# A change to a kernel

A Trainium2 kernel in Tile for eight cores. Each change is traced through the code before it is run; then its result is given, and at the end why.

## The inputs

From the reference program:

~~~python
kernel_name = 'mk_seq_postln_d1_jaxref_r4_28171b'
~~~

The reference program's inputs, by name, type and shape, before any split over the cores:

~~~text
L0_attn_x: bfloat16 [8, 512, 512]
L0_attn_W: bfloat16 [512, 512]
L0_attn_target_W: bfloat16 [512, 512]
L0_attn_delta_W: bfloat16 [512, 512]
L0_ffn_W_syn: bfloat16 [2048, 512]
L0_ffn_b_syn: bfloat16 [2048]
L0_ffn_W_out: bfloat16 [512, 2048]
L0_ffn_b_out: bfloat16 [512]
L0_ffn_gamma: bfloat16 [512]
L0_ffn_beta: bfloat16 [512]
~~~

## The kernel

This version passes the check below.

~~~python
from concourse import mybir
import concourse.bass as bass
from concourse.masks import make_identity
ALU = mybir.AluOpType
AF = mybir.ActivationFunctionType
AX = mybir.AxisListType
ET = mybir.EngineType
f16 = mybir.dt.float16
bf16 = mybir.dt.bfloat16
f32 = mybir.dt.float32
i32 = mybir.dt.int32
i16 = mybir.dt.int16
ALL = [list(range(8))]
NSYN = 2048
CENTER = 199.5
LT_INIT = -(NSYN - CENTER)
EPS = 1e-5
ZQ = 1.2965
SLOPE = 1.0 / 352.6
SPAN = 32.0
DZ = 480
def input_shard_spec():
    r = ("core_a", "core_b", "hbm")
    return {
        "L0_attn_x": (r, None, None),
        "L0_attn_W": (r, None),
        "L0_attn_delta_W": (r, None),
        "L0_ffn_W_syn": (r, None),
        "L0_ffn_W_out": (None, r),
        "L0_ffn_b_syn": (r,),
    }
class Plan:
    LAT = 0.13
    def __init__(self):
        self.ops = []
        self.writer = {}
        self.readers = {}
    def add(self, eng, dur, fn, r=(), w=(), pri=0.0, after=0.0):
        i = len(self.ops)
        deps = set()
        for k in r:
            if k in self.writer:
                deps.add(self.writer[k])
            self.readers.setdefault(k, []).append(i)
        for k in w:
            if k in self.writer:
                deps.add(self.writer[k])
            deps.update(self.readers.get(k, ()))
            self.writer[k] = i
            self.readers[k] = []
        deps.discard(i)
        self.ops.append(dict(eng=eng, dur=dur, fn=fn, deps=deps, pri=pri, after=after))
    def order(self):
        n = len(self.ops)
        done, start, need = [None] * n, [None] * n, [0] * n
        users = [[] for _ in range(n)]
        ready = {}
        for i, o in enumerate(self.ops):
            need[i] = len(o["deps"])
            for d in o["deps"]:
                users[d].append(i)
            if not need[i]:
                ready[i] = 0.0
        free, seq = {}, []
        while ready:
            best = None
            t = 1e30
            at = {}
            for i, rdy in ready.items():
                at[i] = max(rdy, free.get(self.ops[i]["eng"], 0.0))
                key = (at[i], self.ops[i]["pri"], i)
                if best is None or key < best:
                    best = key
            t, eng = best[0], self.ops[best[2]]["eng"]
            _, s, i = min((self.ops[c]["pri"], at[c], c) for c in ready if self.ops[c]["eng"] == eng and at[c] <= t + 0.05)
            o = self.ops[i]
            free[eng] = s + o["dur"]
            done[i], start[i] = s + o["dur"] + o["after"], s
            del ready[i]
            seq.append(i)
            for u in users[i]:
                need[u] -= 1
                if not need[u]:
                    ready[u] = max(done[d] + self.LAT for d in self.ops[u]["deps"])
        self.start, self.done, self.seq = start, done, seq
        return seq
    def emit(self, fill):
        seq = self.order()
        last = 0.0
        for i in seq:
            o = self.ops[i]
            if o["eng"] == PEE:
                fill(last, self.start[i], i)
                last = self.start[i] + o["dur"]
            if o["fn"] is not None:
                o["fn"]()
DVE, ACT, POOL, PEE, SP = "DVE", "ACT", "POOL", "PE", "SP"
MM = 0.263
TR = 0.066
CFG = {'priA': [-27.9, -25.28, -2.83, -2.79], 'priC': [-4.59, -6.29, -0.34, -2.03, -4.52, -2.32, -4.65, -3.67], 'priZ': [-6.39, -5.01, -5.05, -0.55, 0.11, -2.88, -3.77, -0.08], 'pri': [-0.63, -0.83, 0.92, 4.59], 'cnt': ['DADDD', 'AADAD', 'ADAAD', 'AADAD'], 'y': ['POOL', 'DVE', 'POOL', 'POOL'], 'hid': [('DVE', 'POOL'), ('POOL', 'DVE'), ('DVE', 'DVE'), ('DVE', 'DVE')], 'ev': [('ACT', 'ACT'), ('ACT', 'ACT'), ('ACT', 'ACT'), ('ACT', 'ACT')], 'ln': ['ACT', 'ACT', 'DVE', 'DVE'], 'fix': 1.4}
def kernel(tc, ins, outs):
    nc = tc.nc
    V, S, G, PE = nc.vector, nc.scalar, nc.gpsimd, nc.tensor
    x, W, dW = ins["L0_attn_x"], ins["L0_attn_W"], ins["L0_attn_delta_W"]
    Wsyn, Wout = ins["L0_ffn_W_syn"], ins["L0_ffn_W_out"]
    bsyn, bout = ins["L0_ffn_b_syn"], ins["L0_ffn_b_out"]
    gamma, beta = ins["L0_ffn_gamma"], ins["L0_ffn_beta"]
    out = outs[0]
    P = Plan()
    add = P.add
    with (
        tc.tile_pool(name="cst", bufs=1) as cst,
        tc.tile_pool(name="ps", bufs=1, space=bass.MemoryType.PSUM) as psp,
    ):
        def sb(name, shape, dt):
            return cst.tile(shape, dt, name=name)
        totS = sb("totS", [128, 8, 2], f32)
        totO = sb("totO", [128, 8, 2], f32)
        ST = sb("ST", [128, 8, 4, 64], f16)
        WS = [sb(f"WS{j}", [128, 8, 4, 64], f16) for j in range(4)]
        WO = sb("WO", [128, 8, 2, 512], f16)
        og = [sb(f"og{t}", [128, 8, 512], bf16) for t in range(4)]
        fl4 = lambda a: a[:].rearrange("p r a b -> p r (a b)")
        shared = [totS[:], totO[:], fl4(ST), fl4(WO)] + [fl4(w) for w in WS] + [o[:] for o in og]
        sname = ["totS", "totO", "ST", "WO", "WS0", "WS1", "WS2", "WS3", "og0", "og1", "og2", "og3"]
        pzb = [psp.tile([128, 2, 512], f32, name=f"pz{i}") for i in range(2)]
        ptb = [psp.tile([128, 1024], f16, name=f"pt{i}") for i in range(2)]
        pob = [psp.tile([128, 512], f32, name=f"po{i}") for i in range(2)]
        with (
            tc.manual_schedule(engines={ET.PE, ET.Activation, ET.DVE, ET.Pool}),
            tc.collective(replica_groups=ALL, shared_outs=shared, sems=12) as cc,
        ):
            sems = list(cc.sems)
            def gather(i, src, skey, us, pri):
                def f():
                    inc = cc.remote_dma_broadcast_einops(shared[i], src, remote_sem=sems[i], repeat="R p f -> S p R f")
                    cc.wait_inc(sems[i], inc, acquire=[shared[i]])
                add(POOL, 0.06, f, r=[skey], w=["trig" + sname[i]], pri=pri, after=0.4)
                add("DMA", us, None, r=["trig" + sname[i]], w=[sname[i]], pri=pri, after=1.3)
            def load(name, shape, dt, src, us, pri, view=None, r=(), eng=ACT):
                t = sb(name, shape, dt) if shape else None
                dst = t[:] if view is None else (view(t) if shape else view)
                q = nc.sync if eng == SP else nc.scalar
                add(eng, 0.1 if eng == SP else 0.4, lambda: q.dma_start(out=dst, in_=src), r=r, w=["ld" + name], pri=pri, after=0.9)
                add("DMA", us, None, r=["ld" + name], w=[name], pri=pri, after=0.9)
                return t
            ws = load("ws", [128, 2, 512], bf16, Wsyn[:, :].rearrange("(j p) d -> p j d", p=128), 0.8, -82, eng=SP)
            wa = load("wa", [64, 512], bf16, W[:, :], 0.2, -80, eng=SP)
            wd = load("wd", [64, 512], bf16, dW[:, :], 0.2, -79, eng=SP)
            xs = sb("xs", [128, 4, 512], bf16)
            xv = x[0, :, :].rearrange("(t p) i -> p t i", p=128)
            load("xs0", None, None, xv[:, 0:2, :], 0.8, -77, xs[:, 0:2, :], eng=SP)
            bcol = load("bcol", [128, 2], bf16, bsyn[:].rearrange("(j p) -> p j", p=128), 0.1, -76, eng=SP)
            def late_loads():
                load("xs1", None, None, xv[:, 2:4, :], 0.8, -29.5, xs[:, 2:4, :], r=["partSb"])
                wo = load("wo", [128, 4, 256], bf16, Wout[:, :].rearrange("(k p) n -> p k n", p=128), 0.8, -29.4, r=["partSb"])
                return wo
            def last_loads():
                bor = load("bor", [1, 512], bf16, bout[:].unsqueeze(0), 0.02, -2, r=["sq0"])
                gam = load("gam", [128, 512], bf16, gamma[:].unsqueeze(0).broadcast_to([128, 512]), 0.4, -2, r=["sq0"])
                bet = load("bet", [128, 512], bf16, beta[:].unsqueeze(0).broadcast_to([128, 512]), 0.4, -2, r=["sq0"])
                return bor, gam, bet
            idh = sb("idh", [128, 128], f16)
            idb = sb("idb", [128, 128], bf16)
            ones1 = sb("ones1", [1, 128], bf16)
            onesf = sb("onesf", [128, 128], f32)
            iot = sb("iot", [128, 8], f32)
            epst = sb("epst", [128, 1], f32)
            fcst = sb("fcst", [128, 3], f32)
            cbias = sb("cbias", [128, 1], f32)
            dz = sb("dz", [128, 512], f16)
            add(DVE, 0.25, lambda: V.memset(dz[:], 0.0), w=["dz"], pri=-60)
            kk2 = sb("kk2", [128, 3], f32)
            add(ACT, 1.3, lambda: S.preload_act_table_set("sqrt_and_others"), pri=-50)
            add(POOL, 1.6, lambda: make_identity(nc, idh[:]), w=["idh"], pri=-50)
            def consts():
                V.memset(onesf[:], 1.0)
                V.memset(epst[:], EPS)
                V.memset(cbias[:], LT_INIT / 128)
                V.memset(fcst[:, 0:1], 16384.0)
                V.memset(fcst[:, 1:2], 8192.0)
                V.memset(fcst[:, 2:3], 1641.0)
                V.memset(ones1[:], 1.0)
                V.memset(kk2[:, 1:2], -SPAN)
                for k in range(8):
                    V.memset(iot[:, k:k + 1], k - 3.5)
            add(DVE, 0.9, consts, w=["fcst", "cbias", "ones1", "onesf", "epst", "iot", "kk2c"], pri=-50)
            add(DVE, 0.11, lambda: V.tensor_copy(idb[:], idh[:]), r=["idh"], w=["idb"], pri=-40)
            junk = sb("junk", [128, 2048], f16)
            partS = sb("partS", [128, 2], f32)
            partO = sb("partO", [128, 2], f32)
            add(DVE, 0.6, lambda: V.tensor_reduce(partS[:, 0:1], ws[:, 0, :], AX.X, ALU.add, apply_absolute_value=True), r=["ws"], w=["partSa"], pri=-30)
            add(ACT, 0.62, lambda: S.activation(junk[:, 0:512], ws[:, 1, :], AF.Abs, accum_out=partS[:, 1:2]), r=["ws"], w=["partSb"], pri=-30)
            add(POOL, 0.0, None, r=["partSa", "partSb"], w=["partS"], pri=-30)
            gather(0, partS[:], "partS", 0.03, -30)
            wo = late_loads()
            wsum = sb("wsum", [64, 512], f16)
            add(DVE, 0.34, lambda: V.tensor_tensor(wsum[:], wa[:], wd[:], ALU.add), r=["wa", "wd"], w=["wsum"], pri=-29)
            stl = sb("stl", [128, 256], f16)
            def tr_w():
                for k in range(4):
                    PE.transpose(ptb[0][:, k * 64:(k + 1) * 64], wsum[:, k * 128:(k + 1) * 128], idh[0:64, 0:64])
            add(PEE, 0.4, tr_w, r=["wsum", "idh"], w=["pt0"], pri=-28)
            add(ACT, 0.3, lambda: S.copy(stl[:], ptb[0][:, 0:256]), r=["pt0"], w=["stl"], pri=-28)
            gather(2, stl[:], "stl", 1.46, -28)
            xT = sb("xT", [128, 4, 4, 128], bf16)
            for h in range(2):
                pk = f"pt{1 - h}"
                pb = psp_bf(ptb[1 - h], bf16)
                def tr_x(h=h, pb=pb):
                    for tt in range(2):
                        for k in range(4):
                            PE.transpose(pb[:, (tt * 4 + k) * 128:(tt * 4 + k + 1) * 128], xs[:, 2 * h + tt, k * 128:(k + 1) * 128], idb[:])
                add(PEE, 0.6, tr_x, r=[f"xs{h}", "idb"], w=[pk], pri=[-27.5, -20][h])
                add(DVE, 0.6, lambda h=h, pb=pb: V.tensor_copy(xT[:, 2 * h:2 * h + 2, :, :].rearrange("p t k n -> p (t k n)"), pb[:, :]), r=[pk], w=[f"xT{h}"], pri=[-27.5, -20][h])
            def scales(tot, tkey, nm, pri):
                ps = pzb[1][:, 1, 0:16] if nm == "S" else pob[0][:, 0:16]
                pkey = "pz1S" if nm == "S" else "po0"
                add(PEE, 0.14, lambda: PE.matmul(ps, lhsT=onesf[:], rhs=tot[:].rearrange("p r f -> p (r f)"), start=True, stop=True), r=[tkey, "onesf"], w=[pkey], pri=pri)
                sm, th, nth, sc = (sb(a + nm, [128, 1], f32) for a in ("sm", "th", "nth", "sc"))
                add(DVE, 0.08, lambda: V.tensor_reduce(sm[:], ps, AX.X, ALU.add), r=[pkey], w=["sm" + nm], pri=pri)
                inv = 1.0 / (NSYN * 512)
                def f():
                    V.tensor_scalar(th[:], sm[:], 0.5 * inv, 0.5e-8, ALU.mult, ALU.add)
                    V.tensor_scalar(nth[:], sm[:], -0.5 * inv, -0.5e-8, ALU.mult, ALU.add)
                    V.tensor_scalar(sc[:], sm[:], inv, None, ALU.mult)
                add(DVE, 0.21, f, r=["sm" + nm], w=["sc" + nm], pri=pri)
                return th, nth, sc
            def quantise(src, skey, n, nm, sk, sck, pri):
                th, nth, sc = sk
                neg, pos, q = (sb(a + nm, [128, n], f16) for a in ("neg", "pos", "q"))
                d = 0.45 if n == 512 else 0.72
                add(DVE, d, lambda: V.tensor_scalar(neg[:], src, nth[:], sc[:], ALU.is_lt, ALU.mult), r=[skey, sck], w=["neg" + nm], pri=pri)
                add(DVE, d, lambda: V.tensor_scalar(pos[:], src, th[:], sc[:], ALU.is_gt, ALU.mult), r=[skey, sck], w=["pos" + nm], pri=pri)
                add(DVE, d * 0.8, lambda: V.tensor_tensor(q[:], pos[:], neg[:], ALU.subtract), r=["neg" + nm, "pos" + nm], w=["q" + nm], pri=pri)
                return q
            scS = scales(totS, "totS", "S", -26)
            th, nth, sc = scS
            qs, sqa = [], sb("sqa", [128, 3], f32)
            qps = pzb[0][:, 0, :].bitcast(f16).rearrange("p (j k n) -> p j k n", j=2, k=4)
            for j in range(2):
                neg, pos, q, qz = (sb(f"{a}{j}", [128, 512], f16) for a in ("neg", "pos", "q", "qz"))
                q0 = sb(f"q0{j}", [128, 1], f32)
                qT = sb(f"qT{j}", [128, 2, 4, 64], f16)
                qs.append(q)
                pri = [-26, -24.5][j]
                add(DVE, 0.32, lambda neg=neg, j=j: V.tensor_scalar(neg[:], ws[:, j, :], nth[:], sc[:], ALU.is_lt, ALU.mult), r=["ws", "scS"] + ["qz0"] * j, w=[f"neg{j}"], pri=pri)
                add(DVE, 0.32, lambda pos=pos, j=j: V.tensor_scalar(pos[:], ws[:, j, :], th[:], sc[:], ALU.is_gt, ALU.mult), r=["ws", "scS"], w=[f"pos{j}"], pri=pri)
                add(DVE, 0.335, lambda neg=neg, pos=pos, q=q: V.tensor_tensor(q[:], pos[:], neg[:], ALU.subtract), r=[f"neg{j}", f"pos{j}"], w=[f"q{j}"], pri=pri)
                add(DVE, 0.07, lambda q=q, q0=q0: V.tensor_copy(q0[:], q[:, DZ:DZ + 1]), r=[f"q{j}"], w=[f"q0{j}"], pri=pri)
                add(DVE, 0.26, lambda q=q, q0=q0, qz=qz: V.tensor_scalar(qz[:], q[:], q0[:], None, ALU.subtract), r=[f"q{j}", f"q0{j}"], w=[f"qz{j}"], pri=pri)
                add(DVE, 0.07, lambda qz=qz, j=j: V.tensor_copy(qz[:, DZ:DZ + 1], bcol[:, j:j + 1]), r=["bcol"], w=[f"qz{j}"], pri=pri)
                def tr_q(qz=qz, j=j):
                    for k in range(4):
                        PE.transpose(qps[:, j, k, :], qz[:, k * 128:(k + 1) * 128], idh[:])
                add(PEE, 0.3, tr_q, r=[f"qz{j}", "idh"], w=[f"pz0q{j}"], pri=pri)
                add(DVE, 0.33, lambda qT=qT, j=j: V.tensor_copy(qT[:], qps[:, j, :, :].rearrange("p k (h c) -> p h k c", h=2)), r=[f"pz0q{j}"], w=[f"qT{j}"], pri=pri)
                for h in range(2):
                    gather(4 + 2 * j + h, qT[:, h, :, :].rearrange("p k c -> p (k c)"), f"qT{j}", 1.46, pri)
                add(ACT, 0.62, lambda q=q, j=j: S.activation(junk[:, 0:512], q[:], AF.Square, scale=1.0 / 16.0, accum_out=sqa[:, j:j + 1]), r=[f"q{j}"], w=[f"sq{j}"], pri=-5)
            add(ACT, 0.3, lambda: S.activation(junk[:, 0:2], bcol[:], AF.Square, scale=1.0 / 16.0, accum_out=sqa[:, 2:3]), r=["bcol"], w=["sq2"], pri=-5)
            add(PEE, 0.1, lambda: PE.matmul(pzb[1][:, 1, 32:35], lhsT=onesf[:], rhs=sqa[:], start=True, stop=True), r=["sq0", "sq1", "sq2", "onesf"], w=["pz1V"], pri=-5)
            var0, sig, k1 = (sb(a, [128, 1], f32) for a in ("var0", "sig", "k1"))
            add(DVE, 0.08, lambda: V.tensor_reduce(var0[:], pzb[1][:, 1, 32:35], AX.X, ALU.add), r=["pz1V"], w=["var0"], pri=-5)
            add(ACT, 0.1, lambda: S.activation(sig[:], var0[:], AF.Sqrt), r=["var0"], w=["sig"], pri=-5)
            def kconst():
                V.tensor_scalar(k1[:], sig[:], ZQ, None, ALU.mult)
                V.tensor_scalar(kk2[:, 0:1], sig[:], -SPAN * SLOPE, None, ALU.mult)
                V.tensor_scalar(kk2[:, 2:3], sig[:], -SLOPE, None, ALU.mult)
            add(DVE, 0.21, kconst, r=["sig", "kk2c"], w=["k1"], pri=-5)
            bor, gam, bet = last_loads()
            uid = [0]
            fcur, fstp, fthr, fraw, fsgn = (sb(a, [128, 1], f32) for a in ("fcur", "fstp", "fthr", "fraw", "fsgn"))
            fbit = sb("fbit", [128, 1], i16)
            fjunk = sb("fjunk", [128, NSYN], f16)
            def small(shape=(128, 1), dt=f32):
                uid[0] += 1
                return sb(f"sm_{uid[0]}", list(shape), dt), f"sm_{uid[0]}"
            def ln_stats(src, skey, pri):
                st, kst = small((128, 6))
                mv, kmv = small((128, 2))
                rs, krs = small()
                add(DVE, 0.6, lambda: V.bn_stats(st[:], src), r=[skey], w=[kst], pri=pri)
                add(DVE, 0.075, lambda: V.bn_aggr(mv[:], st[:]), r=[kst], w=[kmv], pri=pri - 0.01)
                sd, ksd = small()
                add(ACT, 0.19, lambda: S.activation(sd[:], mv[:, 1:2], AF.Sqrt, bias=epst[:]), r=[kmv, "epst"], w=[ksd], pri=pri - 0.01)
                add(DVE, 0.075, lambda: V.reciprocal(rs[:], sd[:]), r=[ksd], w=[krs], pri=pri - 0.01)
                return mv, kmv, rs, krs
            def neg_mean(mv, kmv, rs, krs, pri):
                nm, knm = small()
                add(DVE, 0.13, lambda: V.tensor_scalar(nm[:], mv[:, 0:1], rs[:], -1.0, ALU.mult, ALU.mult), r=[kmv, krs], w=[knm], pri=pri - 0.01)
                return nm, knm
            x1 = [sb(f"x1_{t}", [128, 512], f16) for t in range(4)]
            xb = [sb(f"xb_{t}", [128, 512], f16) for t in range(4)]
            x1T = [sb(f"x1T_{t}", [128, 4, 128], f16) for t in range(4)]
            phase = {}
            for t in range(4):
                pri = CFG["priA"][t]
                y, yk = pob[t == 1], f"po{int(t == 1)}"
                def mmA(t=t, y=y):
                    for k in range(4):
                        PE.matmul(y[:], lhsT=xT[:, t, k, :], rhs=ST[:, :, k, :], start=(k == 0), stop=False)
                    PE.matmul(y[:], lhsT=idb[:], rhs=xs[:, t, :], start=False, stop=True)
                add(PEE, 4 * MM + 4 * TR, mmA, r=[f"xT{t // 2}", f"xs{t // 2}", "ST", "idb"] + ["pz0q0"] * (t == 1), w=[yk], pri=pri)
                phase[len(P.ops) - 1] = 1
                mv, kmv, rs, krs = ln_stats(y[:], yk, pri)
                nm, knm = neg_mean(mv, kmv, rs, krs, pri)
                add(ACT, 0.66, lambda t=t, y=y, rs=rs, nm=nm: S.activation(x1[t][:], y[:], AF.Identity, scale=rs[:], bias=nm[:]), r=[yk, krs, knm], w=[f"x1_{t}"], pri=pri)
                pk = f"pt{t % 2}"
                def tr1(t=t):
                    for k in range(4):
                        PE.transpose(ptb[t % 2][:, k * 128:(k + 1) * 128], x1[t][:, k * 128:(k + 1) * 128], idh[:])
                add(PEE, 0.28, tr1, r=[f"x1_{t}", "idh"], w=[pk], pri=pri)
                add(DVE, 0.33, lambda t=t: V.tensor_copy(x1T[t][:].rearrange("p k n -> p (k n)"), ptb[t % 2][:, 0:512]), r=[pk], w=[f"x1T_{t}"], pri=pri)
                add(DVE, 0.06, lambda t=t: V.memset(x1T[t][DZ % 128:DZ % 128 + 1, DZ // 128, :], 1.0), w=[f"x1T_{t}"], pri=pri)
                add(POOL, 1.1, lambda t=t: G.tensor_tensor(xb[t][:], x1[t][:], bet[:], ALU.add), r=[f"x1_{t}", "bet"], w=[f"xb_{t}"], pri=5 + t)
            add(DVE, 0.6, lambda: V.tensor_reduce(partO[:, 0:1], wo[:, 0:2, :], AX.XY, ALU.add, apply_absolute_value=True), r=["wo", "x1T_1"], w=["partOa"], pri=-2.2)
            add(ACT, 0.62, lambda: S.activation(junk[:, 0:512], wo[:, 2:4, :].rearrange("p k n -> p (k n)"), AF.Abs, accum_out=partO[:, 1:2]), r=["wo", "x1T_1"], w=["partOb"], pri=-2.2)
            add(POOL, 0.0, None, r=["partOa", "partOb"], w=["partO"], pri=-2.2)
            gather(1, partO[:], "partO", 0.03, -2.2)
            woT = psp_bf(ptb[1], bf16)
            def tr_wo():
                for k in range(4):
                    for j in range(2):
                        PE.transpose(woT[:, j * 512 + k * 128:j * 512 + (k + 1) * 128], wo[:, k, j * 128:(j + 1) * 128], idb[:])
            add(PEE, 0.85, tr_wo, r=["wo", "idb"], w=["pt1"], pri=-2.2)
            scO = scales(totO, "totO", "O", -2)
            q = quantise(woT[:, :], "pt1", 1024, "o", scO, "scO", -2)
            gather(3, q[:], "qo", 5.83, -2)
            grp = lambda ap: ap.rearrange("p (g f) -> p g f", f=2)
            zb = [sb(f"z{t}", [128, NSYN], f16) for t in range(4)]
            mb = [sb(f"m{t}", [128, NSYN], f16) for t in range(4)]
            hTb = [sb(f"hT{i}", [128, 16, 128], f16) for i in range(2)]
            zs_all = []
            for t in range(4):
                zs, kzs = small((128, 2))
                zs_all.append((zs, kzs))
            order = [(0, 0), (0, 1), (1, 0), (1, 1), (2, 0), (2, 1), (3, 0), (3, 1)]
            for n, (t, jp) in enumerate(order):
                i = n % 2
                pb = pzb[i]
                pri = CFG["priC"][n]
                zs, kzs = zs_all[t]
                pks = [f"pz{i}a", f"pz{i}b"]
                for b in range(2):
                    j = 2 * jp + b
                    def mmC(t=t, j=j, b=b, pb=pb):
                        for k in range(4):
                            PE.matmul(pb[:, b, :], lhsT=x1T[t][:, k, :], rhs=WS[j][:, :, k, :], start=(k == 0), stop=(k == 3))
                    early = ([] if n > 1 else ["pz0q0", "pz0q1"] if n == 0 else ["pz1S", "pz1V"])
                    add(PEE, 4 * MM, mmC, r=[f"x1T_{t}", f"WS{j}"], w=[pks[b]] + early, pri=pri)
                    phase[len(P.ops) - 1] = 1
                add(ACT, 1.0, lambda t=t, jp=jp, pb=pb, zs=zs: S.activation(zb[t][:, jp * 1024:(jp + 1) * 1024].rearrange("p (r b c) -> p b r c", r=8, b=2), pb[:].rearrange("p b (r c) -> p b r c", r=8), AF.Copy, accum_out=zs[:, jp:jp + 1]), r=pks, w=[f"z{t}_{jp}", kzs + str(jp)], pri=CFG["priZ"][n])
            for t in range(4):
                pri = CFG["pri"][t]
                z, msk = zb[t], mb[t]
                zr = [f"z{t}_0", f"z{t}_1"]
                mk = f"m{t}"
                zs, kzs = zs_all[t]
                zm, kzm = small()
                add(DVE, 0.07, lambda zm=zm, zs=zs: V.tensor_tensor(zm[:], zs[:, 0:1], zs[:, 1:2], ALU.add), r=[kzs + "0", kzs + "1"], w=[kzm], pri=pri - 0.5)
                st, kst = small((128, 6))
                add(DVE, 0.13, lambda st=st, zm=zm: V.tensor_scalar(st[:, 2:3], zm[:], 1.0 / NSYN, k1[:], ALU.mult, ALU.add), r=[kzm, "k1"], w=[kst + "t"], pri=pri - 0.5)
                def count(s, ks, how, pri=pri, z=z, msk=msk, zr=zr, mk=mk):
                    if how == "A":
                        raw, kraw = small()
                        add(ACT, 2.0, lambda: S.activation(junk[:], z[:], AF.Sign, scale=-1.0, bias=s[:, 2:3], accum_out=raw[:]), r=zr + [ks + "t"], w=[kraw], pri=pri)
                        add(DVE, 0.07, lambda: V.tensor_scalar(s[:, 3:4], raw[:], 0.5, LT_INIT + NSYN / 2, ALU.mult, ALU.add), r=[kraw], w=[ks + "e"], pri=pri - 0.5)
                    elif how == "P":
                        add(DVE, 0.66, lambda: V.tensor_scalar(msk[:], z[:], s[:, 2:3], None, ALU.is_lt), r=zr + [ks + "t"], w=[mk], pri=pri)
                        def fold():
                            for c in range(16):
                                PE.matmul(pob[1][:, 0:128], lhsT=idh[:], rhs=msk[:, c * 128:(c + 1) * 128], start=(c == 0), stop=(c == 15))
                        add(PEE, 16 * TR, fold, r=[mk, "idh"], w=["po1"], pri=pri)
                        add(ACT, 0.32, lambda: S.activation(junk[:, 0:128], pob[1][:, 0:128], AF.Identity, bias=cbias[:], accum_out=s[:, 3:4]), r=["po1", "cbias"], w=[ks + "e"], pri=pri)
                    else:
                        add(DVE, 1.2, lambda: V.tensor_scalar(msk[:], z[:], s[:, 2:3], LT_INIT, ALU.is_lt, ALU.add, accum_out=s[:, 3:4]), r=zr + [ks + "t"], w=[ks + "e", mk], pri=pri)
                count(st, kst, CFG["cnt"][t][0])
                for it in range(4):
                    ns, kns = small((128, 6))
                    if it < 2:
                        add(DVE, 0.13, lambda ns=ns, st=st: V.scalar_tensor_tensor(ns[:, 2:3], st[:, 3:4], kk2[:, 2:3], st[:, 2:3], ALU.mult, ALU.add), r=[kst + "t", kst + "e", "k1"], w=[kns + "t"], pri=pri - 0.5)
                    if it == 0:
                        st, kst = ns, kns
                        count(st, kst, CFG["cnt"][t][1])
                        continue
                    spri = pri - 0.2
                    if it == 1:
                        def bracket(st=st):
                            V.tensor_tensor(st[:, 0:2], st[:, 2:4], kk2[:, 0:2], ALU.add)
                            V.tensor_tensor(st[:, 4:6], st[:, 2:4], kk2[:, 0:2], ALU.subtract)
                        add(DVE, 0.14, bracket, r=[kst + "t", kst + "e", "k1"], w=[kst + "b"], pri=spri)
                    else:
                        spri = pri - 0.5
                    up, kup = small((128, 1), i32)
                    add(DVE, 0.07, lambda up=up, st=st: V.tensor_scalar(up[:], st[:, 3:4], 0.0, None, ALU.is_lt), r=[kst + "e"], w=[kup], pri=spri)
                    dst = grp(ns[:])[:, 0:3:2, :]
                    add(DVE, 0.07, lambda dst=dst, st=st: V.tensor_copy(dst, grp(st[:, 0:4])), r=[kst + "t", kst + "e", kst + "b"], w=[kns + "b"], pri=spri + 0.01)
                    add(DVE, 0.075, lambda dst=dst, st=st, up=up: V.copy_predicated(dst, up[:].unsqueeze(2).broadcast_to([128, 2, 2]), grp(st[:, 2:6])), r=[kst + "t", kst + "e", kst + "b", kup], w=[kns + "b"], pri=spri)
                    if it > 1:
                        df, kdf = small((128, 2))
                        rc, krc = small()
                        u, ku = small()
                        add(DVE, 0.07, lambda df=df, ns=ns: V.tensor_tensor(df[:], ns[:, 0:2], ns[:, 4:6], ALU.subtract), r=[kns + "b"], w=[kdf], pri=spri)
                        add(DVE, 0.075, lambda rc=rc, df=df: V.reciprocal(rc[:], df[:, 1:2]), r=[kdf], w=[krc], pri=spri)
                        add(DVE, 0.13, lambda u=u, df=df, rc=rc, ns=ns: V.scalar_tensor_tensor(u[:], df[:, 0:1], rc[:], ns[:, 1:2], ALU.mult, ALU.mult), r=[kdf, krc, kns + "b"], w=[ku], pri=spri)
                        add(DVE, 0.07, lambda ns=ns, u=u: V.tensor_tensor(ns[:, 2:3], ns[:, 0:1], u[:], ALU.subtract), r=[kns + "b", ku], w=[kns + "t"], pri=spri)
                    if it == 3:
                        e2, ke2 = small()
                        inw, kin = small((128, 1), i32)
                        add(DVE, 0.07, lambda e2=e2, st=st: V.tensor_tensor(e2[:], st[:, 3:4], st[:, 3:4], ALU.mult), r=[kst + "e"], w=[ke2], pri=spri + 0.01)
                        add(DVE, 0.07, lambda e2=e2, inw=inw: V.tensor_scalar(inw[:], e2[:], 16.0, None, ALU.is_le), r=[ke2], w=[kin], pri=spri + 0.01)
                        add(DVE, 0.075, lambda ns=ns, inw=inw, st=st: V.copy_predicated(ns[:, 2:3], inw[:], st[:, 2:3]), r=[kin, kst + "t"], w=[kns + "t"], pri=spri)
                    st, kst = ns, kns
                    count(st, kst, CFG["cnt"][t][it + 1])
                cand, kcand = small((128, 8))
                T, kT = small()
                cj, kcj = small((128, 8))
                okr, kok = small()
                flg, kflg = small((1, 1), i32)
                add(DVE, 0.07, lambda okr=okr, st=st: V.tensor_tensor(okr[:], st[:, 3:4], st[:, 3:4], ALU.mult), r=[kst + "e"], w=[kok], pri=pri - 0.4)
                add(DVE, 0.07, lambda okr=okr: V.tensor_scalar(okr[:], okr[:], 14.0, None, ALU.is_lt), r=[kok], w=[kok], pri=pri - 0.4)
                add(PEE, 0.05, lambda okr=okr: PE.matmul(pob[1][0:1, 0:1], lhsT=okr[:], rhs=onesf[:, 0:1], start=True, stop=True), r=[kok, "onesf"], w=["po1"], pri=pri - 0.5)
                add(DVE, 0.07, lambda flg=flg: V.tensor_scalar(flg[:], pob[1][0:1, 0:1], 127.5, None, ALU.is_lt), r=["po1"], w=[kflg], pri=pri - 0.4)
                R, kR = small()
                add(DVE, 0.07, lambda R=R: V.memset(R[:], 0.0), w=[kR], pri=-4)
                def repair(z=z, R=R, flg=flg, t=t):
                    used = [z, R, flg, fcur, fstp, fthr, fraw, fsgn, fbit, fjunk, fcst]
                    fsem = tc.alloc_semaphore(f"fix{t}")
                    with tc.tile_critical(done={(fsem, 1): used}):
                        rv = S.value_load(flg[0:1, 0:1], min_val=0, max_val=1)
                        with S.If(rv != 0):
                            S.activation(fcur[:], fcst[:, 0:1], AF.Copy)
                            S.activation(fstp[:], fcst[:, 1:2], AF.Copy)
                            S.drain()
                            with S.Fori(0, 15):
                                S.activation(fbit[:], fcur[:], AF.Copy)
                                S.drain()
                                S.activation(fthr[:], fbit[:].bitcast(f16), AF.Copy, scale=1.0 - 2.0 ** -12)
                                S.drain()
                                S.activation(fjunk[:], z[:], AF.Sign, scale=-1.0, bias=fthr[:], accum_out=fraw[:])
                                S.drain()
                                S.activation(fsgn[:], fraw[:], AF.Sign, scale=-1.0, bias=fcst[:, 2:3])
                                S.drain()
                                S.activation(fcur[:], fsgn[:], AF.Identity, scale=fstp[:], bias=fcur[:])
                                S.drain()
                                S.activation(fstp[:], fstp[:], AF.Copy, scale=0.5)
                                S.drain()
                            S.activation(fbit[:], fcur[:], AF.Copy, bias=-0.5)
                            S.drain()
                            S.activation(R[:], fbit[:].bitcast(f16), AF.Copy)
                        S.drain().then_inc(fsem, 1)
                add(ACT, CFG["fix"], repair, r=zr + [kflg, "fcst"], w=[kR], pri=pri - 0.5)
                ye, he = CFG["y"][t], CFG["hid"][t]
                add(ye, 1.14 if ye == DVE else 4.0, lambda z=z, msk=msk, ye=ye: (V if ye == DVE else G).tensor_tensor(msk[:], z[:], msk[:], ALU.mult), r=zr, w=[mk], pri=pri)
                add(DVE, 2.2, lambda cand=cand, msk=msk: V.max(cand[:], msk[:]), r=[mk], w=[kcand], pri=pri)
                add(DVE, 0.14, lambda cj=cj, st=st, cand=cand, T=T: V.scalar_tensor_tensor(cj[:], iot[:], st[:, 3:4], cand[:], ALU.is_equal, ALU.mult, accum_out=T[:]), r=["iot", kst + "e", kcand], w=[kT], pri=pri - 0.5)
                add(DVE, 0.07, lambda T=T, R=R: V.tensor_tensor(T[:], T[:], R[:], ALU.max), r=[kR], w=[kT], pri=pri - 0.45)
                add(DVE, 0.66, lambda z=z, msk=msk, T=T: V.tensor_scalar(msk[:], z[:], T[:], None, ALU.is_ge), r=zr + [kT], w=[mk], pri=pri - 0.3)
                hT, kh = hTb[t % 2], f"hT{t % 2}"
                o, ok = pzb[t // 2][:, t % 2, :], f"pz{t // 2}" + "ab"[t % 2]
                for h in range(2):
                    eng = he[h]
                    hs = slice(h * 1024, (h + 1) * 1024)
                    add(eng, 0.57 if eng == DVE else 2.0, lambda z=z, msk=msk, eng=eng, hs=hs: (V if eng == DVE else G).tensor_tensor(msk[:, hs], z[:, hs], msk[:, hs], ALU.mult), r=zr + [mk], w=[mk + str(h)], pri=pri - 0.3)
                    def trh(h=h, msk=msk):
                        for c in range(8):
                            PE.transpose(ptb[h][:, c * 128:(c + 1) * 128], msk[:, (h * 8 + c) * 128:(h * 8 + c + 1) * 128], idh[:])
                    add(PEE, 8 * TR, trh, r=[mk + str(h), "idh"], w=[f"pt{h}"], pri=pri - 0.5)
                    ee = CFG["ev"][t][h]
                    add(ee, 0.9 if ee == ACT else 0.6, lambda h=h, hT=hT, ee=ee: (S.copy if ee == ACT else V.tensor_copy)(hT[:, h * 8:(h + 1) * 8, :].rearrange("p c n -> p (c n)"), ptb[h][:]), r=[f"pt{h}"], w=[kh + str(h)], pri=pri - 0.5)
                def mmD0(o=o, t=t):
                    PE.matmul(o, lhsT=ones1[:], rhs=bor[:], start=True, stop=False)
                    PE.matmul(o, lhsT=idh[:], rhs=x1[t][:], start=False, stop=False)
                def mmD(h, o=o, hT=hT, t=t):
                    for c in range(8 * h, 8 * h + 8):
                        PE.matmul(o, lhsT=hT[:, c, :], rhs=WO[:, c % 8, c // 8, :], start=False, stop=(c == 15))
                add(PEE, 2 * MM, mmD0, r=["bor", f"x1_{t}", "idh", "ones1"], w=[ok], pri=pri - 0.6)
                add(PEE, 8 * MM, lambda mmD=mmD: mmD(0), r=[kh + "0", "WO"], w=[ok], pri=pri - 0.5)
                add(PEE, 8 * MM, lambda mmD=mmD: mmD(1), r=[kh + "1", "WO"], w=[ok], pri=pri - 0.5)
                lp = pri - 0.4
                mv, kmv, rs, krs = ln_stats(o, ok, lp)
                g2, kg = sb(f"g2_{t}", [128, 512], f16), f"g2_{t}"
                r2, kr = sb(f"r2_{t}", [128, 512], f16), f"r2_{t}"
                if CFG["ln"][t] == DVE:
                    add(DVE, 0.7, lambda g2=g2, o=o, mv=mv: V.scalar_tensor_tensor(g2[:], o, mv[:, 0:1], gam[:], ALU.subtract, ALU.mult), r=[ok, kmv, "gam"], w=[kg], pri=lp)
                    add(DVE, 0.66, lambda r2=r2, g2=g2, rs=rs, t=t: V.scalar_tensor_tensor(r2[:], g2[:], rs[:], xb[t][:], ALU.mult, ALU.add), r=[kg, krs, f"xb_{t}"], w=[kr], pri=lp)
                else:
                    nm, knm = neg_mean(mv, kmv, rs, krs, lp)
                    w2, kw = sb(f"w2_{t}", [128, 512], f16), f"w2_{t}"
                    add(ACT, 0.66, lambda w2=w2, o=o, rs=rs, nm=nm: S.activation(w2[:], o, AF.Identity, scale=rs[:], bias=nm[:]), r=[ok, krs, knm], w=[kw], pri=lp)
                    add(POOL, 1.1, lambda g2=g2, w2=w2: G.tensor_tensor(g2[:], w2[:], gam[:], ALU.mult), r=[kw, "gam"], w=[kg], pri=pri - 0.5)
                    add(POOL, 1.1, lambda r2=r2, g2=g2, t=t: G.tensor_tensor(r2[:], g2[:], xb[t][:], ALU.add), r=[kg, f"xb_{t}"], w=[kr], pri=pri - 0.5)
                mv, kmv, rs, krs = ln_stats(r2[:], kr, lp)
                ob = sb(f"ob{t}", [128, 512], bf16)
                add(DVE, 0.32, lambda ob=ob, r2=r2, mv=mv, rs=rs: V.tensor_scalar(ob[:], r2[:], mv[:, 0:1], rs[:], ALU.subtract, ALU.mult), r=[kr, kmv, krs], w=[f"ob{t}"], pri=lp)
                gather(8 + t, ob[:], f"ob{t}", 2.92, pri - 0.6)
                add(SP, 0.06, lambda t=t: nc.sync.dma_start(out=out[:, t * 128:(t + 1) * 128, :].rearrange("r p d -> p r d"), in_=og[t][:]), r=[f"og{t}"], w=[f"st{t}"], pri=pri, after=0.9)
                add("DMA", 3.15, None, r=[f"st{t}"], w=[f"out{t}"], pri=pri, after=0.9)
            seen = [0]
            def fill(a, b, i):
                seen[0] += i in phase
                if 0 < seen[0] < len(phase):
                    return
                early = seen[0] == 0
                d = 0.213 if early and a < 6 else 0.14
                n = int((0.95 if early else 0.6) * (b - a) / d + 0.5 * early) if b - a > (0.1 if early else 0.4) else 0
                dst = pzb[0][:, 1, 0:256] if early else pob[0][:, 0:256]
                for _ in range(min(n, 200)):
                    PE.matmul(dst, lhsT=dz[:, 0:128], rhs=dz[:, 0:256], start=True, stop=True)
            P.emit(fill)
def psp_bf(tile, dt):
    ap = tile[:]
    if len(ap.shape) == 3:
        ap = ap.rearrange("p a b -> p (a b)")
    return ap.bitcast(dt)[:, 0:1024]
~~~

## The check

Each version is built for the chip and then run in the instruction-level simulator with its race detector on. The run must end, and the outputs must be finite and agree with the reference within bounds. A version can fail by a data race, a semaphore race, a deadlock, NaN or inf, wrong values, a read of memory that it has not written, or a refusal by the build. The simulator fills memory that was never written with NaN and refuses most reads of bytes that still belong to an earlier tile. Tile gives a tile its slot at its first write; tiles of one tag take their slots in the order in which the code first writes them, while other ready work may be reordered; a deadlock over slots is found when the kernel is built.

## Change 1, to the kernel above

~~~diff
--- before.py
+++ after.py
@@ -1,6 +1,8 @@
 from concourse import mybir
 import concourse.bass as bass
+from concourse.libnrt import PhysicalAddress
 from concourse.masks import make_identity
+from concourse.replica_groups import get_dma_mask_from_physical, logical_to_physical_core_id
 ALU = mybir.AluOpType
 AF = mybir.ActivationFunctionType
 AX = mybir.AxisListType
@@ -137,6 +139,19 @@
                     cc.wait_inc(sems[i], inc, acquire=[shared[i]])
                 add(POOL, 0.06, f, r=[skey], w=["trig" + sname[i]], pri=pri, after=0.4)
                 add("DMA", us, None, r=["trig" + sname[i]], w=[sname[i]], pri=pri, after=1.3)
+            def send_first(t, src, skey, pri):
+                def f():
+                    for arm in tc.SwitchCoreId([ET.Pool, ET.SP], n=128):
+                        rank = arm.logical % 8
+                        phys = [int(logical_to_physical_core_id(arm.logical - rank + r)) for r in range(8)]
+                        masks = [get_dma_mask_from_physical(p, phys[0]) for p in phys]
+                        dst = PhysicalAddress.from_phys(phys[0])
+                        cc.remote_dma(og[t][:, rank, :], src, remote_sem=sems[8 + t], pid=dst.pnc, routing_id=dst.rid, dma_engine_mask=masks[rank])
+                        if rank == 0:
+                            cc.wait_inc(sems[8 + t], sum(m.bit_count() for m in masks), acquire=[og[t][:]])
+                            nc.sync.dma_start(out=out[:, t * 128:(t + 1) * 128, :].rearrange("r p d -> p r d"), in_=og[t][:])
+                add(POOL, 0.1, f, r=[skey], w=[f"trigog{t}"], pri=pri, after=0.4)
+                add("DMA", 0.4, None, r=[f"trigog{t}"], w=[f"og{t}"], pri=pri, after=1.3)
             def load(name, shape, dt, src, us, pri, view=None, r=(), eng=ACT):
                 t = sb(name, shape, dt) if shape else None
                 dst = t[:] if view is None else (view(t) if shape else view)
@@ -494,9 +509,8 @@
                 mv, kmv, rs, krs = ln_stats(r2[:], kr, lp)
                 ob = sb(f"ob{t}", [128, 512], bf16)
                 add(DVE, 0.32, lambda ob=ob, r2=r2, mv=mv, rs=rs: V.tensor_scalar(ob[:], r2[:], mv[:, 0:1], rs[:], ALU.subtract, ALU.mult), r=[kr, kmv, krs], w=[f"ob{t}"], pri=lp)
-                gather(8 + t, ob[:], f"ob{t}", 2.92, pri - 0.6)
-                add(SP, 0.06, lambda t=t: nc.sync.dma_start(out=out[:, t * 128:(t + 1) * 128, :].rearrange("r p d -> p r d"), in_=og[t][:]), r=[f"og{t}"], w=[f"st{t}"], pri=pri, after=0.9)
-                add("DMA", 3.15, None, r=[f"st{t}"], w=[f"out{t}"], pri=pri, after=0.9)
+                send_first(t, ob[:], f"ob{t}", pri - 0.6)
+                add("DMA", 3.15, None, r=[f"og{t}"], w=[f"out{t}"], pri=pri, after=0.9)
             seen = [0]
             def fill(a, b, i):
                 seen[0] += i in phase
~~~

### Trace

1. The hunks in order. Hunk 1 adds imports of `PhysicalAddress`, `get_dma_mask_from_physical` and `logical_to_physical_core_id`. Hunk 2 adds `send_first`, which touches `og[t]`, `sems[8 + t]`, the Pool and SP queues and `out`. Hunk 3 replaces `gather(8 + t, ...)`, the SP store op and its `st{t}` key with `send_first(t, ob[:], ...)`, and makes the modelled "DMA" op read `og{t}`. No pool, tag, PSUM bank or tile shape changes.

2. New names. `PhysicalAddress`, `get_dma_mask_from_physical` and `logical_to_physical_core_id` are all imported before use. `ET` is an existing alias, and `tc`, `og`, `sems`, `out` and `cc` are closure names bound before `P.emit(fill)` runs. The helper's parameters `t` and `src` belong to each call, so the four delayed closures do not all see t = 3. The internals of the three imported functions are not printed.

3. Arms by hand. `tc.SwitchCoreId([ET.Pool, ET.SP], n=128)` gives logical ids 0 to 127. Arm 0 has rank 0, with base `arm.logical - rank` = 0 and `phys` for logical 0..7. Arm 5 has rank 5 and the same base 0. Arm 127 has rank 7, base 120, and `phys` for 120..127. All eight members of a group therefore build the same `phys` and the same `masks`, and all address `phys[0]`. `ALL` holds one group of ranks 0..7, so a run on logical cores 0..7 takes arms 0..7.

4. Shapes and destination. `og[t]` is [128, 8, 512] bf16, so `og[t][:, rank, :]` is [128, 512]. `ob` is [128, 512] bf16. Dtype and shape agree, and no cast is asked of the DMA. Rank 0 writes columns 0..511 of the row, rank 3 writes 1536..2047 and rank 7 writes 3584..4095. The eight slices are disjoint and together fill the tile, so the store on core 0 reads no unwritten byte once all eight have landed. The old einops form "R p f -> S p R f" placed rank R in the same slot, so the row order in `out` is unchanged.

5. Does the wait cover all senders? Rank r sends with `dma_engine_mask=masks[rank]`, and rank 0 waits for `sum(m.bit_count() for m in masks)`. If each engine in the mask posts one increment, the sum equals exactly what the eight sends post. The Trainium skill describes a completion increment as counting participating engines, each engine's +1 landing after its data, and says only the full count means everything has arrived. The wait is for the full total, so one sender's increments cannot stand in for another's. How `remote_dma` counts with a mask is not printed; the code's own sum states that intent.

6. Could different uses share a semaphore? `sems=12`, and indices 8..11 are used once each, one for each t. Gathers use 0..7: totS 0, totO 1, ST 2, WO 3, WS 4..7. No index is reused, so no foreign increment reaches `sems[8 + t]`. On ranks 1..7 nobody increments or waits on these four.

7. Does the Python-level repetition matter? `cc.wait_inc` is traced in arms 0, 8, 16 and so on, sixteen times for one semaphore. If a running total were carried from arm to arm, arm 8 would wait too long, but arm 0 is traced first and is the one that executes in a group of cores 0..7. How the builder merges arm state is left out.

8. Is the source ready? `add(POOL, 0.1, f, r=[skey], ...)` has `skey` = `ob{t}`, written by the DVE op `V.tensor_scalar(ob[:], ...)`. The plan emits the send after that producer, and Tile places the cross-engine semaphore from the tracked read of `ob`. Nothing rewrites `ob{t}`, as each t has its own tile in a `bufs=1` pool, so an outstanding send cannot lose its source.

9. Is the store ordered after the arrivals? Inside the rank 0 arm, `cc.wait_inc(..., acquire=[og[t][:]])` precedes `nc.sync.dma_start(out=..., in_=og[t][:])`. The acquire covers the whole of `og[t]`, and the store reads the whole of it. This is the same handshake as the removed gather and store, now in one arm. The engine list names Pool, which sends, and SP, which stores, so both engines that hold instructions take the branch.

10. Can it deadlock? Should Pool on core 0 block in the t = 0 wait, core 0 would delay its later Pool work: the `G.tensor_tensor` operations and later sends. The wait needs the other seven cores' t = 0 `ob`. Those need WO, WS and the totals from core 0, whose triggers (gathers 0..7) precede any `ob` by data dependence: `mmD` reads `WO`, and `mmC` reads every `WS{j}`. So core 0 has triggered all broadcasts before its first send. Ranks 1..7 need nothing further from core 0 after that. No cycle forms. SP's input loads (`ws`, `wa`, `wd`, `xs0`, `bcol`) precede the first arm on the queue, since the output depends on them.

11. Neighbours and removed blocks. The SP op wrote `st{t}`, read only by the modelled "DMA" op, which now reads `og{t}`; its `fn` is None, so no instruction hangs on it. The wait that went with the gather on ranks 1..7 is removed together with the only reader of `og` there. Pool arms add branches on Pool and SP only; the `S.If` repair stays on ScalarE, so the two controls do not nest.

12. What of `out` on ranks 1..7? Previously every core stored the full `out`; now only rank 0 stores it, so seven copies are never written. If the check read every core's copy, NaN would appear there. `input_shard_spec` shards inputs only, and no output spec is printed. The helper's intent is that the first core's copy is the result. The lines that say which copy is compared are left out. This is the main exposure.

13. Could the remote write arrive before `og` is usable? `og[t]` remains in `shared`, given to `tc.collective(shared_outs=shared, ...)`, and no other line writes it on core 0. The senders' data depend on gathers that core 0 itself triggered, so core 0 is inside the collective by then.

14. Weighing. Slices, counts, semaphore indices and order all close on the printed lines. The riskiest access is the SP read of `og[t]` on core 0 against eight remote writes, closed by `cc.wait_inc(..., acquire=[og[t][:]])` with the full mask sum. Remaining doubt lies in the unwritten `out` on ranks 1..7, which would show as NaN, and in the builder's treatment of waits inside switch arms. The forecast is a pass with moderate confidence.

Verdict before the run: it passes the check (chance of passing: 66 in 100).

### Result

The version passed the check.

## Why change 1 passed

A near version read memory that it had not written, or went out of bounds:

~~~text
concourse.bass_interp.WorkerFailure: Worker process crashed during simulation: 3 (exit code 1), 4 (exit code 1), 5 (exit code 1), 6 (exit code 1), 7 (exit code 1), 8 (exit code 1)
Worker 3 raised RuntimeError: Attempt to read data for sbuf tensor og0_108 (id: 14) accessed memory that's uninitialized
(The other workers' errors are in this exception's `raised`, and on stderr.)
~~~

From that version to this one:

~~~diff
--- before.py
+++ after.py
@@ -142,5 +142,5 @@
             def send_first(t, src, skey, pri):
                 def f():
-                    for arm in tc.SwitchCoreId([ET.Pool], n=128):
+                    for arm in tc.SwitchCoreId([ET.Pool, ET.SP], n=128):
                         rank = arm.logical % 8
                         phys = [int(logical_to_physical_core_id(arm.logical - rank + r)) for r in range(8)]
@@ -150,4 +150,5 @@
                         if rank == 0:
                             cc.wait_inc(sems[8 + t], sum(m.bit_count() for m in masks), acquire=[og[t][:]])
+                            nc.sync.dma_start(out=out[:, t * 128:(t + 1) * 128, :].rearrange("r p d -> p r d"), in_=og[t][:])
                 add(POOL, 0.1, f, r=[skey], w=[f"trigog{t}"], pri=pri, after=0.4)
                 add("DMA", 0.4, None, r=[f"trigog{t}"], w=[f"og{t}"], pri=pri, after=1.3)
@@ -510,6 +511,5 @@
                 add(DVE, 0.32, lambda ob=ob, r2=r2, mv=mv, rs=rs: V.tensor_scalar(ob[:], r2[:], mv[:, 0:1], rs[:], ALU.subtract, ALU.mult), r=[kr, kmv, krs], w=[f"ob{t}"], pri=lp)
                 send_first(t, ob[:], f"ob{t}", pri - 0.6)
-                add(SP, 0.06, lambda t=t: nc.sync.dma_start(out=out[:, t * 128:(t + 1) * 128, :].rearrange("r p d -> p r d"), in_=og[t][:]), r=[f"og{t}"], w=[f"st{t}"], pri=pri, after=0.9)
-                add("DMA", 3.15, None, r=[f"st{t}"], w=[f"out{t}"], pri=pri, after=0.9)
+                add("DMA", 3.15, None, r=[f"og{t}"], w=[f"out{t}"], pri=pri, after=0.9)
             seen = [0]
             def fill(a, b, i):
~~~

On each core other than rank 0, nothing writes `og[t]` any more, because every core sends to `phys[0]`. So no instruction there may read it. The line that keeps this right is the store inside `if rank == 0:`, the only reader of `og[t]`, with `ET.SP` in the switch so that SP branches too.

On rank 0 the eight sends fill `og[t][:, rank, :]`, ranks 0 to 7. `cc.wait_inc` only announces the count; it holds no engine. The announced sum is `sum(m.bit_count() for m in masks)`, and `acquire=[og[t][:]]` makes the later SP read of `og[t]` wait for it. A dependent inside the arm waits for that arm's own count.

The near version kept `add(SP, ...)` after the switch, so every core issued the store. The join pads the other arms up to the largest count, so the store there was not held back: it read an empty tile. The message says so for `og0_108`, raised on worker 3, with workers 3 to 8 crashed. Moving the store into the arm removes that read.

The rule, that most reads need an earlier write into that core's own copy of the tile, whichever core sends it, comes from the code and the message.

On a chip. No chip run of this version is shown, and a pass in the simulator leaves that open.

The trace in hindsight. The forecast was right. One sentence of step 6 is false: on ranks 1..7 the four semaphores are not left alone, since the join pads those arms up to rank 0's count and the end of the kernel waits for every announced count. That does no harm here, because the padding meets the wait. Steps 9 and 11 decided it: the store sits behind the acquire in rank 0's arm, and the removal took away the "only reader of `og` there" on ranks 1..7. Recounted: sixteen arms have rank 0, indices 8 to 11 serve t = 0 to 3, and the eight slices fill 4096 columns.

Step 10's blocking premise never arises, since `cc.wait_inc` holds no engine. Step 7's doubt about totals across arms is closed too: arms may announce different totals, and a dependent inside an arm waits for that arm's count. Step 12 rested on left-out lines; the pass settles that the unwritten `out` on ranks 1..7 does not fail the check. Step 5's engine count under a mask rested on the code's own sum, and the pass fits it.

To carry over. When an all-core gather becomes a send to one core, check that every reader of the destination sits in that core's arm, and that the reader's engine is in the switch's engine list.
